# A change to a kernel

A Trainium2 kernel in raw Bass. Each change is traced through the code before it is run; then its result is given, and at the end why.

## The inputs

The reference program's inputs, by name, type and shape:

~~~text
x: float32 [32, 128, 512]
itok_B_0_7: int32 [32]
itok_B_0_8: int32 [32]
condB_tauraws: float32 [32]
cond_256: float32 [32, 128]
condB_bn2: float32 [32]
cond_1024: float32 [32, 512]
condB_zX: float32 [32]
condB_zY: float32 [32]
condB_zR: float32 [32]
L0_cond_weight: float32 [8, 512, 512]
L0_cond_bias: float32 [8, 512]
L1_cond_W1: float32 [10, 512, 128]
L1_cond_b1: float32 [10, 128]
L1_cond_W2: float32 [10, 128, 512]
L1_cond_b2: float32 [10, 512]
L1_cond_gamma: float32 [10, 512]
L1_cond_beta: float32 [10, 512]
L2_cond_tau_ctx: float32 []
L2_cond_Wg: float32 [512, 1024]
L2_cond_bg: float32 [512]
L2_cond_Wn1: float32 [128, 512]
L2_cond_bn1: float32 [128]
L2_cond_Wsoma: float32 [512, 512]
L2_cond_bsoma: float32 [512]
L2_cond_Wtemp: float32 [512, 512]
L2_cond_btemp: float32 [512]
L2_cond_Wout: float32 [512, 512]
L2_cond_gamma: float32 [512]
L2_cond_beta: float32 [512]
~~~

## The kernel

This version passes the check below. Parts that the changes do not touch are left out, as marked.

~~~python
import concourse.bass as bass
from concourse import mybir
from contextlib import ExitStack
def cond_resid_kernel(nc, x, subject, language, tau, wn2, bn2, blend, zx, zy, zr, l0_w, l0_b,
                      l1_w1, l1_b1, l1_w2, l1_b2, l1_gamma, l1_beta, tau_ctx, wg, bg, wn1, bn1,
                      wsoma, bsoma, wtemp, btemp, wout, l2_gamma, l2_beta, out):
    f32, f32r, bf16, i32 = mybir.dt.float32, mybir.dt.float32r, mybir.dt.bfloat16, mybir.dt.int32
    ALU, ACT, AX = mybir.AluOpType, mybir.ActivationFunctionType, mybir.AxisListType
    P = 128
    NB, T, C = x.shape
    NS = l0_w.shape[0]
    NL, _, H1 = l1_w1.shape
    D = tau.shape[0]
    HN = wn1.shape[1]
    CC = C // P
    Q = 8
    NK = T // Q
    KG = P // D
    NG = NK // KG
    QUAD = 32
    EPS = 1e-5
    W_TILES = [(0,), (1, 7), (2, 6), (3, 5), (4,)]
    NW = len(W_TILES)
    assert T == P and D == QUAD and C == 512 and H1 == P and HN == P and NL <= QUAD and NS <= QUAD
    with ExitStack() as ctx:
        def sb(name, shape, dt=f32):
            return ctx.enter_context(nc.sbuf_tensor(name, shape, dt))
        def sem(name):
            return ctx.enter_context(nc.semaphore(name))
        wg_r = sb("wg_r", [P, 2, 2 * CC, C], f32r)
        wsoma_r = sb("wsoma_r", [P, 2, CC, C], f32r)
        wn1_r = sb("wn1_r", [P, 2, CC, HN], f32r)
# ... lines 33 to 39 stand in the diff
        PART_ROW = (0, 2 * QUAD, 3 * QUAD)
        TB = {}
        at = 0
        for name, width in (("b0", C), ("b2", C), ("bg", C), ("bsoma", C),
                            ("btemp", C), ("b1", H1), ("bn1", HN)):
            TB[name] = (at, width)
            at += width
        tables = sb("tables", [P, at], bf16)
# ... lines 48 to 51 left out
        ones = sb("ones", [P, P], bf16)
        subj_hot = sb("subj_hot", [P, NB], bf16)
# ... lines 54 to 57 left out
        neigh = sb("neigh", [P, P])
        decay = sb("decay", [P, NK, D])
        spread = sb("spread", [P, KG, Q])
        blend_n = sb("blend_n", [P, C])
        vj = sb("vj", [P, Q, C], f32r)
        ctx_decay = sb("ctx_decay", [P, CC, T])
        gamma2 = sb("gamma2", [P, C])
        beta2 = sb("beta2", [P, C])
        zt = sb("zt", [P, NB, 4])
        zb = sb("zb", [P, 2, 4])
        bn2_c = sb("bn2_c", [P, 1])
        lo_rows = sb("lo_rows", [P, 1])
        scal = sb("scal", [P, 3])
        ids_sb = sb("ids_sb", [1, 2, NB], i32)
# ... lines 72 to 81 stand in the diff
        work = sb("work", [P, n_work])
# ... lines 83 to 99 stand in the diff
        st_c, mv_c, rs_c = sm[:, 16:22], sm[:, 24:26], sm[:, 28:31]
        prep = [n_table]
        def scratch(width, dt=f32):
            v = work[:, prep[0]:prep[0] + width]
# ... lines 104 to 116 stand in the diff
        e_j_f, p_f, alpha_j, alpha_ctx = scratch(Q), scratch(1), scratch(Q), scratch(1)
# ... lines 118 to 129 stand in the diff
        bank = [ctx.enter_context(nc.psum_tensor(f"bank{i}", [P, C], f32)) for i in range(8)]
        B_XG, B_C, B_A1, B_MOD, B_WG, B_R0, B_A2, B_R1 = bank
        h1_ps, h1T_ps, mt_ps, mn_ps = (B_MOD[:, 0:HN], B_MOD[:, P:2 * P], B_MOD[:, 2 * P:3 * P],
# ... lines 133 to 136 left out
        raw_loaded = [sem(f"raw_loaded_{n}") for n in ("wg_x", "wg_ctx", "wsoma", "wtemp", "wout")]
        wn1_loaded = sem("wn1_loaded")
        hi_made = sem("hi_made")
        lo_made = sem("lo_made")
        lo_made_pool = sem("lo_made_pool")
# ... lines 142 to 162 left out
        vj_lo = sem("vj_lo")
# ... lines 164 to 166 left out
        S = {n: sem(n) for n in ("x_loaded", "w0_loaded", "w1_loaded", "w2_loaded", "gamma_loaded", "beta_loaded",
                                 "out_stored")}
        names = """subj_set lang_set zb_set mix_set
            xT_turned xT_ready l0_done x1_ready x1T_turned x1T_ready h_done h_ready hT_turned hT_ready
            l1_done y_ready st1_ready mv1_ready ve1_ready rs1_ready nm1_ready n1_ready
            ng1_ready xb_ready x2_ready x2T_turned ctx_ready x2hi_ready x2lo_ready ctxhi_ready ctxlo_ready
# ... lines 173 to 179 stand in the diff
        def transfers(b, par):
            return 8 * b + 16 - 8 * par
        def live(b):
            return not isinstance(b, int) or 0 <= b < NB
        def past(b, n):
            return not isinstance(b, int) or b >= n
        def first(i):
            return isinstance(i, int) and i == -2
        def steps(engine, step):
# ... lines 189 to 192 left out
                step(i + 1, 1)
            for i in (NB - 2, NB - 1):
# ... lines 195 to 201 stand in the diff
        ACC_AT = {j: n for n, j in enumerate(j for js in W_TILES for j in js if j)}
        block = ctx.enter_context(nc.Block())
        @block.sync
# ... lines 205 to 214 stand in the diff
                load_matrix(1)
                for dst, src in ((idr[:, 0], subject), (idr[:, 1], language), (zraw[:, 0], zx), (zraw[:, 1], zy), (zraw[:, 2], zr)):
                    sp.dma_start(dst, src.partition_broadcast(P)).then_inc(const2_loaded, 16)
                sp.dma_start(wn1_raw, wn1.rearrange("(a p) h -> p a h", p=P)).then_inc(wn1_loaded, 16)
                load_matrix(2)
# ... lines 220 to 234 stand in the diff
                    if past(b, 1):
                        sp.wait_ge(S["l1_done"], b)
                    sp.dma_start(w2_t[:, :], l1_w2[bass.ds(l_id, 1)].rearrange("l h c -> (l h) c")).then_inc(S["w2_loaded"], 16)
                    if past(b, 1):
                        sp.wait_ge(S["ng1_ready"], b)
                    sp.dma_start(gamma_t[:, :], l1_gamma[bass.ds(l_id, 1)].rearrange("l c -> (l c)").partition_broadcast(P)).then_inc(S["gamma_loaded"], 16)
                    if past(b, 1):
                        sp.wait_ge(S["x2_ready"], b)
                    elif isinstance(b, int) and b == 0:
                        sp.wait_ge(tables_ready, 1)
                    sp.dma_start(xb, l1_beta[bass.ds(l_id, 1)].rearrange("l c -> (l c)").partition_broadcast(P)).then_inc(S["beta_loaded"], 16)
                def store_row(b):
                    sp.wait_ge(S["fin_ready"], b + 1)
                    sp.dma_start(out[bass.ds(b, 1)].rearrange("a t c -> (a t) c"), fin).then_inc(S["out_stored"], 16)
                def step(i, par):
                    if live(i + 2):
# ... lines 251 to 253 left out
                steps(sp, step)
                store_row(NB - 1)
                sp.wait_ge(S["out_stored"], 16 * NB)
        @block.gpsimd
        def _(pool):
            g_ = nc.gpsimd
            g_.memset(ident[:, :], 0.0).then_inc(pool_done, 1)
# ... lines 261 to 279 left out
            for n, value in enumerate((-0.5, EPS, -1.0)):
                g_.memset(scal[:, n:n + 1], value).then_inc(pool_done, 1)
            g_.memset(neigh[:, :], 0.0).then_inc(pool_done, 1)
# ... lines 283 to 290 left out
            def late_constants():
                pool.wait_ge(raw_decay, 2)
                g_.affine_select(out=decay[:, :, :], in_=decay[:, :, :], compare_op=ALU.is_ge, fill=0.0, base=-1,
                                 pattern=[[Q, NK], [0, D]], channel_multiplier=-1).then_inc(pool_done, 1)
                g_.affine_select(out=spread[:, :, :], in_=spread[:, :, :], compare_op=ALU.is_ge, fill=0.0, base=0,
                                 pattern=[[-D, KG], [0, Q]], channel_multiplier=1).then_inc(pool_done, 1)
                pool.wait_ge(pool_done, N_POOL - 1)
                g_.affine_select(out=spread[:, :, :], in_=spread[:, :, :], compare_op=ALU.is_ge, fill=0.0, base=D - 1,
                                 pattern=[[D, KG], [0, Q]], channel_multiplier=-1).then_inc(pool_done, 1)
                pool.wait_ge(pool_done, N_POOL)
                pool.wait_ge(S["lang_set"], 1)
# ... lines 302 to 314 stand in the diff
                at_ = 0
                for j in W_TILES[w]:
                    n = NK * (Q - j)
                    dst = pj[:, 0].rearrange("p (a t) -> p a t", a=CC)[:, :, NK * j:T]
                    src = pj[:, 1 + w % 2, at_:at_ + CC * n].rearrange("p (a t) -> p a t", a=CC)
                    if ACC_AT[j] or past(B, 1):
                        pool.wait_ge(S["acc_ready"], (Q - 1) * B + ACC_AT[j])
                    g_.tensor_tensor(dst, dst, src, ALU.add).then_inc(S["acc_ready"], 1)
                    at_ += CC * n
            def rstd(par_mv, par_rs, n, b):
# ... lines 325 to 328 left out
                g_.tensor_tensor(par_rs[:, 2:3], par_mv[:, 0:1], scal[:, 2:3], ALU.mult).then_inc(S[f"ve{n}_ready"], 1)
                pool.wait_ge(S[f"ve{n}_ready"], b + 1)
                g_.tensor_tensor(par_rs[:, 1:2], par_rs[:, 0:1], scal[:, 0:1], ALU.pow).then_inc(S[f"rs{n}_ready"], 1)
                pool.wait_ge(S[f"rs{n}_ready"], b + 1)
                g_.tensor_tensor(par_rs[:, 2:3], par_rs[:, 2:3], par_rs[:, 1:2], ALU.mult).then_inc(S[f"nm{n}_ready"], 1)
            def step(i, par):
                A, B, Cr = i + 2, i + 1, i
                if live(A):
                    if past(A, 1):
                        pool.wait_ge(S["l0_done"], A)
                    g_.tensor_copy(subj_rows[:, :], subj_hot[:, bass.ds(A, 1)].to_broadcast([P, T])).then_inc(S["subj_set"], 1)
                    if past(A, 1):
                        pool.wait_ge(S["l1_done"], A)
# ... lines 342 to 347 stand in the diff
                        pool.wait_ge(S["x3_ready"], B - 1)
                    g_.tensor_tensor(x2b[:, 1 - par], x2, beta2[:, :], ALU.add).then_inc(S["x2b_ready"], 1)
                    pool.wait_ge(S["ctxhi_ready"], B + 1)
                    g_.tensor_tensor(ctxh[:, 1], ctxT, ctxh[:, 0].bitcast(f32), ALU.subtract).then_inc(S["ctxlo_ready"], 1)
                if live(Cr):
                    if past(Cr, 2):
                        pool.wait_ge(S["fin_ready"], Cr - 1)
                    g_.tensor_copy(zb[:, par], zt[:, bass.ds(Cr, 1), :].rearrange("p a z -> p (a z)")).then_inc(S["zb_set"], 1)
                    pool.wait_ge(S["zb_set"], Cr + 1)
                    if past(Cr, 1):
                        pool.wait_ge(S["lap_done"], Cr)
                    g_.tensor_tensor(mixt, neigh[:, :], zb[:, par, 1:2].to_broadcast([P, P]), ALU.mult).then_inc(S["mix_set"], 1)
                    g_.tensor_tensor(mixi, ident[:, :], zb[:, par, 0:1].to_broadcast([P, P]), ALU.mult).then_inc(S["mix_set"], 1)
                    pool.wait_ge(S["mix_set"], 3 * Cr + 2)
                    g_.tensor_tensor(mix, mixt, mixi, ALU.add).then_inc(S["mix_set"], 1)
                if live(B):
                    pool.wait_ge(S["ghi_ready"], B + 1)
                    g_.tensor_tensor(gh[:, 1], g, gh[:, 0].bitcast(f32), ALU.subtract).then_inc(S["glo_ready"], 1)
                    for w in range(1, NW - 1):
                        add_terms(B, w)
                if live(A):
                    pool.wait_ge(S["beta_loaded"], 16 * (A + 1))
                    pool.wait_ge(S["x1_ready"], A + 1)
                    g_.tensor_tensor(xb, xb, x1, ALU.add).then_inc(S["xb_ready"], 1)
# ... lines 372 to 375 left out
                if live(Cr):
                    pool.wait_ge(S["n2_ready"], Cr + 1)
                    g_.tensor_tensor(x3, x3, gamma2[:, :], ALU.mult).then_inc(S["ng2_ready"], 1)
                    pool.wait_ge(S["ng2_ready"], Cr + 1)
                    g_.tensor_tensor(x3, x3, x2b[:, par], ALU.add).then_inc(S["x3_ready"], 1)
# ... lines 381 to 386 stand in the diff
                    add_terms(B, NW - 1)
            steps(pool, step)
        @block.scalar
        def _(act):
            a_ = nc.scalar
# ... lines 392 to 398 left out
                    act.dma_start(work[0:src.shape[0], o:o + w], src).then_inc(rows_loaded, 16)
            def hi_parts(n):
# ... lines 401 to 407 stand in the diff
            a_.activation(wn1_r[:, 0], wn1_raw, ACT.Copy).then_inc(wn1_hi, 1)
            hi_parts(2)
            act.wait_ge(const_loaded, N_CONST * 16)
            a_.activation(wn2_t[:, :].rearrange("p (r d) -> p r d", r=KG), wn2_raw.unsqueeze(1).to_broadcast([P, KG, D]), ACT.Copy).then_inc(wn1_hi, 1)
            a_.activation(lnat2, lnat, ACT.Abs).then_inc(achain, 1)
            act.wait_ge(achain, 1)
            a_.activation(lnat2, lnat2, ACT.Exp, scale=-1.0).then_inc(achain, 1)
            act.wait_ge(achain, 2)
            a_.activation(lnat2, lnat2, ACT.Ln, bias=1.0).then_inc(achain, 1)
            hi_parts(3)
            act.wait_ge(blend_shift, 1)
            a_.activation(bl_t, bl_t, ACT.Exp).then_inc(blend_exp, 1)
            act.wait_ge(expo_ready, 1)
            a_.activation(decay[:, :, :], decay[:, :, :], ACT.Exp).then_inc(raw_decay, 1)
# ... lines 422 to 427 stand in the diff
                for j in range(Q):
                    act.wait_ge(vj_full, j + 1)
                    a_.activation(vj[:, j], vtmp[:, j % 2], ACT.Copy).then_inc(vj_hi, 1)
            def step(i, par):
                A, B, Cr = i + 2, i + 1, i
                if live(B):
                    act.wait_ge(S["ctx_ready"], B + 1)
                    if past(B, 1):
                        act.wait_ge(S["wg_done"], B)
                    a_.activation(ctxh[:, 0], ctxT, ACT.Copy).then_inc(S["ctxhi_ready"], 1)
                if live(B):
                    act.wait_ge(S["h1_done"], B + 1)
                    if past(B, 1):
                        act.wait_ge(S["h1T_turned"], B)
                    a_.activation(h1, h1_ps, ACT.Gelu).then_inc(S["h1_ready"], 1)
                if live(Cr):
# ... lines 444 to 449 stand in the diff
                if live(B):
                    act.wait_ge(S["h1T_turned"], B + 1)
                    if past(B, 1):
                        act.wait_ge(S["mod_done"], B)
# ... lines 454 to 464 stand in the diff
                        act.wait_ge(S["m_ready"], B)
                    a_.activation(mt, mt_ps, ACT.Tanh, bias=bn2_c[:, :], scale=0.5).then_inc(S["mt_ready"], 1)
# ... lines 467 to 472 stand in the diff
                    act.wait_ge(S["sgT_turned"], Cr + 1)
                    if past(Cr, 1):
                        act.wait_ge(S["out_done"], Cr)
                    a_.activation(sgh[:, 0], B_C[:, :], ACT.Copy).then_inc(S["sgT_ready"], 1)
                if live(B):
                    act.wait_ge(S["gT_turned"], B + 1)
                    if past(B, 1):
                        act.wait_ge(S["p_ready"], NW * B)
                    a_.activation(gT.rearrange("p (a q k) -> p a q k", a=CC, q=Q),
                                  B_XG[:, :].rearrange("p (a k q) -> p a q k", a=CC, q=Q), ACT.Copy).then_inc(S["gT_ready"], 1)
                    act.wait_ge(S["amat_ready"], B + 1)
                    if past(B, 1):
                        act.wait_ge(S["state_done"], NG * B)
# ... lines 486 to 498 stand in the diff
                    a_.activation(h, B_A1[:, 0:H1], ACT.Relu).then_inc(S["h_ready"], 1)
                if live(A):
# ... lines 501 to 503 left out
                    a_.activation(hT, B_A1[:, H1:2 * H1], ACT.Copy).then_inc(S["hT_ready"], 1)
                if live(Cr):
# ... lines 506 to 512 stand in the diff
                    a_.activation(x3, B_C[:, :], ACT.Identity, scale=rs_c[:, 1:2], bias=rs_c[:, 2:3]).then_inc(S["n2_ready"], 1)
                if live(A):
                    act.wait_ge(S["nm1_ready"], A + 1)
                    if past(A, 1):
                        act.wait_ge(S["x2_ready"], A)
# ... lines 518 to 523 stand in the diff
                if live(A):
                    act.wait_ge(S["x2T_turned"], A + 1)
                    if past(A, 1):
                        act.wait_ge(S["soma_done"], A)
                    a_.activation(x2h[:, 0], B_XG[:, :], ACT.Copy).then_inc(S["x2hi_ready"], 1)
                if live(B):
                    act.wait_ge(S["spread_done"], NG * (B + 1))
                    if live(A):
                        act.wait_ge(S["h_done"], A + 1)
                    if past(B, 1):
                        act.wait_ge(S["tn_turned"], B)
# ... lines 535 to 542 stand in the diff
        def _(dve):
            v_ = nc.vector
            v_.memset(work[0:QUAD, 0:n_table], 0.0).then_inc(rows_zeroed, 1)
            done = [0]
            def link(ins):
                ins.then_inc(dchain, 1)
                done[0] += 1
                dve.wait_ge(dchain, done[0])
            def lo_parts(n):
# ... lines 552 to 558 stand in the diff
            link(v_.memset(tables[QUAD:2 * QUAD, :], 0.0))
            lo_parts(0)
            lo_parts(1)
            dve.wait_ge(rows_loaded, 7 * 16)
            for part in range(3):
                rows = slice(PART_ROW[part], PART_ROW[part] + QUAD)
                if part:
                    before = slice(PART_ROW[part - 1], PART_ROW[part - 1] + QUAD)
                    link(v_.tensor_tensor(work[rows, 0:n_table], work[before, 0:n_table], tables[before, :], ALU.subtract))
                link(v_.tensor_copy(tables[rows, :], work[rows, 0:n_table]))
            dve.wait_ge(wn1_hi, 1)
            link(v_.tensor_tensor(wn1_r[:, 1], wn1_raw, wn1_r[:, 0].bitcast(f32), ALU.subtract))
# ... lines 571 to 588 left out
            v_.tensor_tensor(bl_t, bl_ps, bl_m.unsqueeze(2).to_broadcast([P, CC, D]), ALU.subtract).then_inc(blend_shift, 1)
# ... lines 590 to 592 left out
            for r in range(KG):
                v_.tensor_tensor(bl_rep[:, :, r], bl_t, bl_m.unsqueeze(2).to_broadcast([P, CC, D]), ALU.mult).then_inc(blend_soft, 1)
# ... lines 595 to 600 left out
            link(v_.tensor_scalar(decay[:, :, :], e_decay, 0.0, None, ALU.max))
            link(v_.tensor_tensor(decay[:, :, :], decay[:, :, :],
                                  lnat[:, 0:D].unsqueeze(1).to_broadcast([P, NK, D]), ALU.mult))
# ... lines 604 to 606 left out
            dve.wait_ge(achain, 5)
            link(v_.tensor_scalar(ctx_decay[:, :, :], ctx_decay[:, :, :], alpha_ctx, None, ALU.mult))
# ... lines 609 to 621 stand in the diff
                v_.bn_stats(st, src).then_inc(S[f"st{n}_ready"], 1)
                dve.wait_ge(S[f"st{n}_ready"], b + 1)
# ... lines 624 to 632 left out
            def chunk_terms(B, w):
                dve.wait_ge(S["w_done"], NW * B + w + 1)
                if w == 0:
                    if past(B, 1):
                        dve.wait_ge(S["temp_ready"], B)
# ... lines 638 to 643 stand in the diff
                    n = NK * (Q - j)
                    cols = slice(at_, at_ + CC * n)
                    ins = v_.tensor_tensor(pj[:, slot, cols].rearrange("p (a t) -> p a t", a=CC),
                                           ring[(w + 1) % 2][:, cols].rearrange("p (a t) -> p a t", a=CC),
                                           gT.rearrange("p (a t) -> p a t", a=CC)[:, :, 0:n], ALU.mult)
                    at_ += CC * n
                ins.then_inc(S["p_ready"], 1)
            def step(i, par):
                A, B, Cr = i + 2, i + 1, i
                if live(Cr):
                    dve.wait_ge(S["tn_turned"], Cr + 1)
                    dve.wait_ge(S["acc_ready"], (Q - 1) * (Cr + 1))
                    if past(Cr, 1):
                        dve.wait_ge(S["gate_done"], Cr)
                    v_.tensor_tensor(tempT.rearrange("p (a k q) -> p a k q", a=CC, q=Q),
                                     B_C[:, :].rearrange("p (a k q) -> p a k q", a=CC, q=Q),
# ... lines 660 to 668 stand in the diff
                    dve.wait_ge(S["m_ready"], B + 1)
                    v_.tensor_scalar(msh[:, :], m, lo_rows[:, :], None, ALU.mult).then_inc(S["msh_ready"], 1)
                    dve.wait_ge(S["msh_ready"], B + 1)
                    v_.tensor_tensor(ms[:, :].rearrange("p (q k) -> p q k", q=Q), m.rearrange("p (k q) -> p q k", q=Q),
                                     msh[:, :].bitcast(f32).rearrange("p (k q) -> p q k", q=Q), ALU.subtract).then_inc(S["ms_ready"], 1)
                    dve.wait_ge(S["tg_ready"], B + 1)
                    v_.scalar_tensor_tensor(g, g, 1.0, x2, ALU.add, ALU.mult).then_inc(S["g_ready"], 1)
                if live(Cr):
                    dve.wait_ge(S["sgT_ready"], Cr + 1)
                    v_.tensor_tensor(sgh[:, 1], B_C[:, :], sgh[:, 0].bitcast(f32), ALU.subtract).then_inc(S["sgTlo_ready"], 1)
                if live(B):
# ... lines 680 to 682 left out
                    v_.tensor_tensor(amat.rearrange("p (k d) -> p k d", d=D), decay[:, :, :],
                                     mn_ps[:, 0:D].unsqueeze(1).to_broadcast([P, NK, D]), ALU.mult).then_inc(S["amat_ready"], 1)
                if live(B):
                    dve.wait_ge(S["gT_ready"], B + 1)
                    chunk_terms(B, 0)
                    dve.wait_ge(S["amathi_ready"], B + 1)
                    v_.tensor_tensor(amath[:, 1], amat, amath[:, 0].bitcast(f32), ALU.subtract).then_inc(S["amatlo_ready"], 1)
# ... lines 690 to 692 left out
                if live(A):
                    dve.wait_ge(S["l0_done"], A + 1)
# ... lines 695 to 697 left out
                    v_.tensor_tensor(x1, B_A2[:, :], x_sb, ALU.add).then_inc(S["x1_ready"], 1)
                if first(i):
                    late_constants(1)
# ... lines 701 to 713 stand in the diff
                if live(A):
                    dve.wait_ge(S["y_ready"], A + 1)
                    stats(y, st_a, 1, A)
                if live(B):
                    chunk_terms(B, NW - 1)
# ... lines 719 to 723 left out
                if first(i):
                    dve.wait_ge(pool_done, N_POOL)
                    dve.wait_ge(vj_lo, Q)
                    dve.wait_ge(lo_made, CC * 4)
                    dve.wait_ge(lo_made_pool, CC)
                    dve.wait_ge(wn1_hi, 2)
                if live(A):
                    dve.wait_ge(S["n1_ready"], A + 1)
                    dve.wait_ge(S["gamma_loaded"], 16 * (A + 1))
                    v_.tensor_tensor(n1, n1, gamma_t[:, :], ALU.mult).then_inc(S["ng1_ready"], 1)
# ... lines 734 to 738 left out
                    v_.tensor_tensor(x2, n1, xb, ALU.add).then_inc(S["x2_ready"], 1)
# ... lines 740 to 742 left out
                if live(A):
                    dve.wait_ge(S["x2hi_ready"], A + 1)
                    v_.tensor_tensor(x2h[:, 1], B_XG[:, :], x2h[:, 0].bitcast(f32), ALU.subtract).then_inc(S["x2lo_ready"], 1)
# ... lines 746 to 751 stand in the diff
                    dve.wait_ge(S["lap_done"], Cr + 1)
                    dve.wait_ge(S["nb_ready"], Cr + 1)
                    dve.wait_ge(S["nbe_ready"], Cr + 1)
# ... lines 755 to 762 stand in the diff
        def _(pe):
            mm = nc.tensor.matmul
            def turn(dst, src, n=CC):
                for a in range(n):
                    ins = nc.tensor.transpose(dst[:, a * P:(a + 1) * P], src[:, a * P:(a + 1) * P], ident[:, :])
                return ins
            def whole(dst, lhs, rhs, blocks=range(CC), start=False):
                for a in blocks:
                    ins = mm(dst, lhs[:, a * P:(a + 1) * P], rhs[:, a], start=(start and a == 0), stop=(a == CC - 1))
                return ins
            def split_hi(dst, lhs, rhs, first=0, blocks=range(CC), start=False):
                for a in blocks:
                    for part in range(2):
                        ins = mm(dst, lhs[0][:, a * P:(a + 1) * P], rhs[:, part, first + a],
                                 start=(start and a + part == 0), stop=False)
                return ins
            def split_lo(dst, lhs, rhs, first=0, blocks=range(CC), stop=False):
                for a in blocks:
                    ins = mm(dst, lhs[1][:, a * P:(a + 1) * P], rhs[:, 0, first + a], start=False, stop=(stop and a == CC - 1))
                return ins
            def split(dst, lhs, rhs, first=0, blocks=range(CC), stop=False):
# ... lines 784 to 789 stand in the diff
            for a in range(CC):
                ins = nc.tensor.transpose(bank[2][:, a * D:(a + 1) * D], bl_raw[0:D, a * P:(a + 1) * P], ident[0:D, 0:D])
            ins.then_inc(blend_turned, 1)
            pe.wait_ge(blend_soft, KG)
            for a in range(CC):
                ins = nc.tensor.transpose(bank[3][:, a * P:(a + 1) * P], bl_rep[:, a].rearrange("p r d -> p (r d)"), ident[:, :])
            ins.then_inc(blend_back, 1)
            pe.wait_ge(tables_ready, 1)
            def chunk_weights(B, w):
# ... lines 799 to 802 left out
                if w >= 2:
                    pe.wait_ge(S["p_ready"], NW * B + w - 1)
# ... lines 805 to 807 left out
                for j in W_TILES[w]:
                    n = NK * (Q - j)
                    for a in range(CC):
                        ins = mm(ring[(1 + w) % 2][:, at_ + a * n:at_ + (a + 1) * n], vj[:, j, a * P:(a + 1) * P],
# ... lines 812 to 814 left out
            def state(B, s_):
# ... lines 816 to 821 left out
                for a_part, g_part in ((0, 0), (0, 1), (1, 0)):
                    ins = mm(state_bank[s_][:, :], amath[:, a_part, s_ * P:(s_ + 1) * P], gh[:, g_part],
                             start=(a_part + g_part == 0), stop=(a_part == 1))
                ins.then_inc(S["state_done"], 1)
            def soma_part(B, blocks):
                if blocks[0] == 0:
                    mm(B_MOD[:, :], ones[:, :], table("bsoma"), start=True, stop=False)
                ins = split(B_MOD[:, :], x2_parts, wsoma_r, blocks=blocks, stop=True)
                if blocks[-1] == CC - 1:
                    ins.then_inc(S["soma_done"], 1)
            def spread_states(B):
                pe.wait_ge(S["u_ready"], NG * (B + 1))
                for s_ in range(NG):
                    ins = mm(B_WG[s_ * QUAD:(s_ + 1) * QUAD, :], spread[:, :, :].rearrange("p k q -> p (k q)"), u[:, s_],
                             start=True, stop=True, tile_position=(0, s_ * QUAD))
                    ins.then_inc(S["spread_done"], 1)
            def step(i, par):
# ... lines 839 to 855 left out
                if live(Cr):
# ... lines 857 to 860 left out
                    split_lo(B_C[:, :], temp_parts, wtemp_r, stop=True).then_inc(S["gate_done"], 1)
                if live(B):
                    pe.wait_ge(S["h1_ready"], B + 1)
                    nc.tensor.transpose(h1T_ps, h1, ident[:, :]).then_inc(S["h1T_turned"], 1)
                if live(A):
# ... lines 866 to 868 left out
                    turn(B_A1, x_sb).then_inc(S["xT_turned"], 1)
                if live(B):
                    pe.wait_ge(S["ctxhi_ready"], B + 1)
                    pe.wait_ge(S["ctxlo_ready"], B + 1)
                    split(B_WG[:, :], ctx_parts, wg_r, CC, range(2))
                    pe.wait_ge(S["h1T_ready"], B + 1)
                    mm(mt_ps, wn2_t[:, :], h1T, start=True, stop=True).then_inc(S["mod_done"], 1)
                    split(B_WG[:, :], ctx_parts, wg_r, CC, range(2, CC), stop=True).then_inc(S["wg_done"], 1)
                if live(Cr):
                    pe.wait_ge(S["sg_ready"], Cr + 1)
                    turn(B_C, sg).then_inc(S["sgT_turned"], 1)
                if live(B):
# ... lines 881 to 899 stand in the diff
                        chunk_weights(B, a - 2)
                if live(Cr):
                    pe.wait_ge(S["sgTlo_ready"], Cr + 1)
                    split_hi(B_C[:, :], sg_parts, wout_r, blocks=(0, 1), start=True)
                if live(B):
                    chunk_weights(B, 2)
                if live(A):
                    pe.wait_ge(S["x1_ready"], A + 1)
                    turn(B_A1, x1).then_inc(S["x1T_turned"], 1)
                if live(Cr):
                    split_hi(B_C[:, :], sg_parts, wout_r, blocks=(2, 3))
                if live(B):
                    chunk_weights(B, 3)
                if live(A):
# ... lines 914 to 917 left out
                    whole(B_A1[:, 0:H1], actT, w1_t).then_inc(S["h_done"], 1)
# ... lines 919 to 977 left out
~~~

## The check

Each version is built for the chip and then run in the instruction-level simulator with its race detector on. The run must end, and the outputs must be finite and agree with the reference within bounds. A version can fail by a data race, a semaphore race, a deadlock, NaN or inf, wrong values, a read of memory that it has not written, or a refusal by the build. The simulator fills memory that was never written with NaN and refuses most reads of bytes that still belong to an earlier tile.

## Change 1, to the kernel above

~~~diff
--- before.py
+++ after.py
@@ -33,7 +33,8 @@
         wtemp_r = sb("wtemp_r", [P, 2, CC, C], f32r)
         wout_r = sb("wout_r", [P, 2, CC, C], f32r)
         wn2_t = sb("wn2_t", [P, P])
-        w0_t = sb("w0_t", [P, CC, C])
+        w0_land = sb("w0_land", [P, CC // 2, C])
+        w0_r = sb("w0_r", [P, 2, CC, C], f32r)
         w1_t = sb("w1_t", [P, CC, H1])
         w2_t = sb("w2_t", [P, C])
         gamma_t = sb("gamma_t", [P, C])
@@ -72,10 +73,10 @@
         n_work = 0
         plan = {}
         for name, width in (("actT", C), ("x1", C), ("h", H1), ("hT", H1), ("y", C),
-                            ("n1", C), ("xb", C), ("x2", C), ("ctxT", C), ("g", C), ("gT", C), ("h1", HN),
+                            ("xb", C), ("x2", C), ("h1", HN),
                             ("h1T", HN), ("mt", T), ("m", T), ("pj", 3 * C),
                             ("u", NG * C), ("tempT", C), ("soma", C),
-                            ("x3", C), ("x2b", 2 * C), ("sq", C), ("nb", C), ("fin", C),
+                            ("x3", C), ("x2b", 2 * C), ("nb", C),
                             ("mix", P), ("mixt", P), ("mixi", P), ("small", 64), ("x", C)):
             plan[name] = (n_work, width)
             n_work += width
@@ -83,17 +84,22 @@
         def buf(name):
             o, w = plan[name]
             return work[:, o:o + w]
-        x_sb, fin = buf("x"), buf("fin")
-        actT, x1, h, hT, y, n1, xb, x2 = (buf(n) for n in ("actT", "x1", "h", "hT", "y", "n1", "xb", "x2"))
-        ctxT, g, gT, h1, h1T, mt, m = (buf(n) for n in ("ctxT", "g", "gT", "h1", "h1T", "mt", "m"))
+        x_sb = buf("x")
+        actT, x1, h, hT, y, xb, x2 = (buf(n) for n in ("actT", "x1", "h", "hT", "y", "xb", "x2"))
+        n1 = y
+        h1, h1T, mt, m = (buf(n) for n in ("h1", "h1T", "mt", "m"))
         pj = buf("pj").rearrange("p (w c) -> p w c", w=3)
         u = buf("u").rearrange("p (a c) -> p a c", a=NG)
         tempT, soma, x3 = (buf(n) for n in ("tempT", "soma", "x3"))
         amat = u[:, NG - 1]
         tn = actT
         sg = tempT
+        gT = tempT
+        g = soma
+        ctxT = pj[:, 2]
         x2b = buf("x2b").rearrange("p (a c) -> p a c", a=2)
-        sq, nb = buf("sq"), buf("nb")
+        nb = buf("nb")
+        sq, fin = x3, nb
         mix, mixt, mixi = buf("mix"), buf("mixt"), buf("mixi")
         sm = buf("small")
         st_a, mv_a, rs_a = sm[:, 0:6], sm[:, 8:10], sm[:, 12:15]
@@ -104,13 +110,16 @@
             prep[0] += width
             assert prep[0] <= plan["small"][0]
             return v.bitcast(dt) if dt is not f32 else v
-        raw = scratch(3 * CC * C).rearrange("p (s a c) -> p s a c", s=3, a=CC)
+        raw = scratch(2 * CC * C).rearrange("p (s a c) -> p s a c", s=2, a=CC)
         lnat, lnat2 = scratch(D + 2), scratch(D + 2)
         zraw = scratch(3 * NB).rearrange("p (z b) -> p z b", z=3)
         idr = scratch(2 * NB, i32).rearrange("p (z b) -> p z b", z=2)
         idf = scratch(2 * NB).rearrange("p (z b) -> p z b", z=2)
-        wn1_raw, wn2_raw, bl_raw = scratch(CC * HN).rearrange("p (a h) -> p a h", a=CC), scratch(D), scratch(C)
-        e_decay = scratch(NK * D, i32).rearrange("p (k d) -> p k d", k=NK)
+        wn1_raw, wn2_raw = scratch(CC * HN).rearrange("p (a h) -> p a h", a=CC), scratch(D)
+        early = scratch(2 * C)
+        e_decay = early[:, 0:NK * D].bitcast(i32).rearrange("p (k d) -> p k d", k=NK)
+        bl_raw = early[:, C:2 * C]
+        vtmp = early.rearrange("p (s c) -> p s c", s=2)
         e_spread = scratch(Q * KG, i32).rearrange("p (k q) -> p k q", q=Q)
         e_spread_f = scratch(Q * KG).rearrange("p (k q) -> p k q", q=Q)
         e_j, e_p = scratch(Q, i32), scratch(1, i32)
@@ -118,12 +127,12 @@
         bl_m = scratch(CC)
         bl_t = scratch(CC * D).rearrange("p (a d) -> p a d", a=CC)
         bl_rep = scratch(CC * KG * D).rearrange("p (a r d) -> p a r d", a=CC, r=KG)
-        vtmp = scratch(2 * C).rearrange("p (s c) -> p s c", s=2)
         x2h = sb("x2h", [P, 2, C], f32r)
         ctxh = sb("ctxh", [P, 2, C], f32r)
         temph = sb("temph", [P, 2, C], f32r)
         sgh = ctxh
         gh = temph
+        xh = temph
         amath = sb("amath", [P, 2, C], f32r)
         ms = sb("ms", [P, T], f32r)
         msh = sb("msh", [P, T], f32r)
@@ -173,7 +182,7 @@
             h1_done h1_ready h1T_turned h1T_ready mod_done mt_ready m_ready msh_ready ms_ready mn_turned
             amat_ready wg_done tg_ready g_ready gT_turned gT_ready w_done p_ready acc_ready soma_done
             soma_ready state_done u_ready spread_done tn_ready tn_turned temp_ready x2b_ready gate_done gate_ready sg_ready
-            temphi_ready templo_ready sgTlo_ready ghi_ready glo_ready amathi_ready amatlo_ready
+            temphi_ready templo_ready sgTlo_ready ghi_ready glo_ready xTlo_ready w0hi_ready w0lo_ready amathi_ready amatlo_ready
             sgT_turned sgT_ready out_done st2_ready mv2_ready ve2_ready rs2_ready nm2_ready n2_ready
             ng2_ready x3_ready sq_ready nb_ready nbe_ready lap_done lap_ready fin_ready""".split()
         S.update({n: sem(n) for n in names})
@@ -195,7 +204,7 @@
                 step(i, i % 2)
         MATRICES = [(wg[0:C], wg_r[:, :, 0:CC], 1.0), (wg[C:2 * C], wg_r[:, :, CC:2 * CC], 1.0),
                     (wsoma, wsoma_r, 1.0), (wtemp, wtemp_r, 1.0), (wout, wout_r, 0.5)]
-        BY_POOL = 3
+        BY_POOL = 2
         N_CONST = 8
         N_CONST2 = 5
         N_POOL = 6 + 4 + 3
@@ -205,10 +214,13 @@
         def _(sp):
             with nc.allow_non_contiguous_dma(reason="small constant rows and columns"):
                 def load_matrix(n):
-                    if n >= 3:
-                        sp.wait_ge(hi_made, CC * (n - 2))
-                        sp.wait_ge(lo_made, CC * (n - 2))
-                    sp.dma_start(raw[:, n % 3], MATRICES[n][0].rearrange("(a p) c -> p a c", p=P)).then_inc(raw_loaded[n], 16)
+                    if n >= 2:
+                        sp.wait_ge(hi_made, CC * (n - 1))
+                        if n - 2 == BY_POOL:
+                            sp.wait_ge(lo_made_pool, CC)
+                        else:
+                            sp.wait_ge(lo_made, CC * (n - 1))
+                    sp.dma_start(raw[:, n % 2], MATRICES[n][0].rearrange("(a p) c -> p a c", p=P)).then_inc(raw_loaded[n], 16)
                 sp.dma_start(ids_sb[0:1, 0, :], subject.rearrange("(a b) -> a b", a=1)).then_inc(ids_loaded, 16)
                 sp.dma_start(ids_sb[0:1, 1, :], language.rearrange("(a b) -> a b", a=1)).then_inc(ids_loaded, 16)
                 load_matrix(0)
@@ -220,15 +232,20 @@
                 load_matrix(3)
                 load_matrix(4)
                 sp.wait_ge(ids_loaded, 2 * 16)
+                def load_w0(b, half, s_id):
+                    if half or past(b, 1):
+                        sp.wait_ge(S["w0hi_ready"], 2 * b + half)
+                        sp.wait_ge(S["w0lo_ready"], 2 * b + half)
+                    blocks = slice(half * P * CC // 2, (half + 1) * P * CC // 2)
+                    sp.dma_start(w0_land[:, :, :], l0_w[bass.ds(s_id, 1), blocks].rearrange("s (a p) c -> p (s a) c", p=P)).then_inc(S["w0_loaded"], 16)
                 def load_row(b):
                     s_id = sp.value_load(ids_sb[0:1, 0, bass.ds(b, 1)], min_val=0, max_val=NS - 1)
                     l_id = sp.value_load(ids_sb[0:1, 1, bass.ds(b, 1)], min_val=0, max_val=NL - 1)
-                    if past(b, 1):
-                        sp.wait_ge(S["l0_done"], b)
-                    sp.dma_start(w0_t[:, :, :], l0_w[bass.ds(s_id, 1)].rearrange("s (a p) c -> p (s a) c", p=P)).then_inc(S["w0_loaded"], 16)
+                    load_w0(b, 0, s_id)
                     if past(b, 1):
                         sp.wait_ge(S["x1_ready"], b)
                     sp.dma_start(x_sb, x[bass.ds(b, 1)].rearrange("a t c -> (a t) c")).then_inc(S["x_loaded"], 16)
+                    load_w0(b, 1, s_id)
                     if past(b, 1):
                         sp.wait_ge(S["h_done"], b)
                     sp.dma_start(w1_t[:, :, :], l1_w1[bass.ds(l_id, 1)].rearrange("l (a p) h -> p (l a) h", p=P)).then_inc(S["w1_loaded"], 16)
@@ -302,13 +319,12 @@
                 for j in range(Q):
                     pool.wait_ge(vj_hi, j + 1)
                     g_.tensor_tensor(vj[P // 2:P, j], vtmp[P // 2:P, j % 2], vj[P // 2:P, j].bitcast(f32), ALU.subtract).then_inc(vj_lo, 1)
-                pool.wait_ge(vj_lo, Q)
-                for a in range(CC):
-                    parts = MATRICES[BY_POOL][1]
-                    pool.wait_ge(hi_made, CC * BY_POOL + a + 1)
-                    g_.tensor_tensor(parts[:, 1, a], raw[:, BY_POOL % 3, a], parts[:, 0, a].bitcast(f32), ALU.subtract).then_inc(lo_made_pool, 1)
             pool.wait_ge(pool_done, n_done)
             assert n_done == N_POOL - 3
+            for a in range(CC):
+                parts = MATRICES[BY_POOL][1]
+                pool.wait_ge(hi_made, CC * BY_POOL + a + 1)
+                g_.tensor_tensor(parts[:, 1, a], raw[:, BY_POOL % 2, a], parts[:, 0, a].bitcast(f32), ALU.subtract).then_inc(lo_made_pool, 1)
             pool.wait_ge(tables_ready, 1)
             def add_terms(B, w):
                 pool.wait_ge(S["p_ready"], NW * B + w + 1)
@@ -342,6 +358,7 @@
                     g_.tensor_copy(lang_rows[:, :], lang_hot[:, bass.ds(A, 1)].to_broadcast([P, T])).then_inc(S["lang_set"], 1)
                 if first(i):
                     late_constants()
+                    pool.wait_ge(vj_lo, Q)
                 if live(B):
                     pool.wait_ge(S["x2_ready"], B + 1)
                     if past(B, 2):
@@ -381,6 +398,7 @@
                     pool.wait_ge(S["x3_ready"], Cr + 1)
                     if past(Cr, 1):
                         pool.wait_ge(S["lap_ready"], Cr)
+                        pool.wait_ge(S["out_stored"], 16 * Cr)
                     g_.tensor_tensor(nb[:, 1:C - 1], x3[:, 0:C - 2], x3[:, 2:C], ALU.add).then_inc(S["nb_ready"], 1)
                     g_.tensor_tensor(nb[:, 0:C:C - 1], x3[:, 1:C - 1:C - 3], x3[:, 1:C - 1:C - 3], ALU.add).then_inc(S["nbe_ready"], 1)
                 if live(B):
@@ -401,7 +419,7 @@
                 act.wait_ge(raw_loaded[n], 16)
                 _, parts, factor = MATRICES[n]
                 for a in range(CC):
-                    a_.activation(parts[:, 0, a], raw[:, n % 3, a], ACT.Copy, scale=factor).then_inc(hi_made, 1)
+                    a_.activation(parts[:, 0, a], raw[:, n % 2, a], ACT.Copy, scale=factor).then_inc(hi_made, 1)
             hi_parts(0)
             hi_parts(1)
             act.wait_ge(wn1_loaded, 16)
@@ -422,6 +440,12 @@
             a_.activation(spread[:, :, :], e_spread_f, ACT.Exp, scale=lnat[:, D:D + 1]).then_inc(raw_decay, 1)
             a_.activation(alpha_j, e_j_f, ACT.Exp, scale=lnat[:, D:D + 1]).then_inc(achain, 1)
             a_.activation(alpha_ctx, lnat[:, D + 1:D + 2], ACT.Exp).then_inc(achain, 1)
+            def w0_hi(b, half):
+                act.wait_ge(S["w0_loaded"], 32 * b + 16 * half + 16)
+                if past(b, 1):
+                    act.wait_ge(S["l0_done"], b)
+                a_.activation(w0_r[:, 0, half * CC // 2:(half + 1) * CC // 2], w0_land[:, :, :], ACT.Copy).then_inc(S["w0hi_ready"], 1)
+            w0_hi(0, 0)
             act.wait_ge(tables_ready, 1)
             def late_constants():
                 hi_parts(4)
@@ -444,6 +468,9 @@
                     act.wait_ge(S["temp_ready"], Cr + 1)
                     act.wait_ge(S["state_done"], NG * (Cr + 1))
                     a_.activation(temph[:, 0], tempT, ACT.Copy).then_inc(S["temphi_ready"], 1)
+                if live(A):
+                    w0_hi(A, 1)
+                if live(Cr):
                     act.wait_ge(S["gate_done"], Cr + 1)
                     act.wait_ge(S["templo_ready"], Cr + 1)
                     a_.activation(sg, B_C[:, :], ACT.Tanh, scale=0.5).then_inc(S["gate_ready"], 1)
@@ -454,11 +481,9 @@
                     a_.activation(h1T, h1T_ps, ACT.Copy).then_inc(S["h1T_ready"], 1)
                 if live(A):
                     act.wait_ge(S["xT_turned"], A + 1)
-                    if past(A, 1):
-                        act.wait_ge(S["h_done"], A)
-                    if past(A, 2):
-                        act.wait_ge(S["tn_turned"], A - 1)
-                    a_.activation(actT, B_A1[:, :], ACT.Copy).then_inc(S["xT_ready"], 1)
+                    if live(Cr):
+                        act.wait_ge(S["gate_done"], Cr + 1)
+                    a_.activation(xh[:, 0], B_A1[:, :], ACT.Copy).then_inc(S["xT_ready"], 1)
                 if live(B):
                     act.wait_ge(S["mod_done"], B + 1)
                     if past(B, 1):
@@ -467,6 +492,8 @@
                     act.wait_ge(S["wg_done"], B + 1)
                     if past(B, 1):
                         act.wait_ge(S["glo_ready"], B)
+                    if live(Cr):
+                        act.wait_ge(S["sg_ready"], Cr + 1)
                         act.wait_ge(S["gT_turned"], B)
                     a_.activation(g, B_WG[:, :], ACT.Tanh, scale=0.5).then_inc(S["tg_ready"], 1)
                 if live(Cr):
@@ -486,13 +513,18 @@
                         act.wait_ge(S["gate_done"], B)
                     a_.activation(amath[:, 0], amat, ACT.Copy).then_inc(S["amathi_ready"], 1)
                     act.wait_ge(S["g_ready"], B + 1)
+                    if live(A):
+                        act.wait_ge(S["l0_done"], A + 1)
                     a_.activation(gh[:, 0], g, ACT.Copy).then_inc(S["ghi_ready"], 1)
                 if first(i):
                     late_constants()
                 if live(A):
                     act.wait_ge(S["x1T_turned"], A + 1)
-                    act.wait_ge(S["l0_done"], A + 1)
+                    if live(Cr):
+                        act.wait_ge(S["tn_turned"], Cr + 1)
                     a_.activation(actT, B_A1[:, :], ACT.Copy).then_inc(S["x1T_ready"], 1)
+                    if live(A + 1):
+                        w0_hi(A + 1, 0)
                     act.wait_ge(S["h_done"], A + 1)
                     if past(A, 1):
                         act.wait_ge(S["hT_turned"], A)
@@ -506,7 +538,7 @@
                     act.wait_ge(S["nm2_ready"], Cr + 1)
                     act.wait_ge(S["out_done"], Cr + 1)
                     if past(Cr, 1):
-                        act.wait_ge(S["sq_ready"], Cr)
+                        act.wait_ge(S["fin_ready"], Cr)
                         act.wait_ge(S["nbe_ready"], Cr)
                         act.wait_ge(S["nb_ready"], Cr)
                         act.wait_ge(S["lap_done"], Cr)
@@ -518,6 +550,7 @@
                     a_.activation(n1, y, ACT.Identity, scale=rs_a[:, 1:2], bias=rs_a[:, 2:3]).then_inc(S["n1_ready"], 1)
                 if live(B):
                     act.wait_ge(S["soma_done"], B + 1)
+                    act.wait_ge(S["glo_ready"], B + 1)
                     if past(B, 1):
                         act.wait_ge(S["sg_ready"], B)
                     a_.activation(soma, B_MOD[:, :], ACT.Gelu).then_inc(S["soma_ready"], 1)
@@ -535,8 +568,9 @@
                     a_.activation(tn, B_WG[:, :], ACT.Copy).then_inc(S["tn_ready"], 1)
                 if live(Cr):
                     act.wait_ge(S["x3_ready"], Cr + 1)
-                    if past(Cr, 1):
-                        act.wait_ge(S["fin_ready"], Cr)
+                    act.wait_ge(S["lap_done"], Cr + 1)
+                    act.wait_ge(S["nb_ready"], Cr + 1)
+                    act.wait_ge(S["nbe_ready"], Cr + 1)
                     a_.activation(sq, x3, ACT.Square).then_inc(S["sq_ready"], 1)
             steps(act, step)
         @block.vector
@@ -552,7 +586,7 @@
                 _, parts, factor = MATRICES[n]
                 for a in range(CC):
                     dve.wait_ge(hi_made, CC * n + a + 1)
-                    v_.scalar_tensor_tensor(parts[:, 1, a], raw[:, n % 3, a], factor, parts[:, 0, a].bitcast(f32),
+                    v_.scalar_tensor_tensor(parts[:, 1, a], raw[:, n % 2, a], factor, parts[:, 0, a].bitcast(f32),
                                             ALU.mult, ALU.subtract).then_inc(lo_made, 1)
             for r in range(KG):
                 link(v_.memset(lo_rows[r * D:(r + 1) * D, :], float(r % 2)))
@@ -609,13 +643,18 @@
             dve.wait_ge(blend_copied, 1)
             v_.memset(ctx_decay[:, :, 0:1], 0.0).then_inc(tables_ready, 1)
             dve.wait_ge(tables_ready, 1)
+            def w0_lo(b, half):
+                dve.wait_ge(S["w0hi_ready"], 2 * b + half + 1)
+                blocks = slice(half * CC // 2, (half + 1) * CC // 2)
+                v_.tensor_tensor(w0_r[:, 1, blocks], w0_land[:, :, :], w0_r[:, 0, blocks].bitcast(f32), ALU.subtract).then_inc(S["w0lo_ready"], 1)
+            w0_lo(0, 0)
             def late_constants(half):
                 for j in ((0, 1, 2, 3, 4, 5), (6, 7))[half]:
                     if j >= 2:
                         dve.wait_ge(vj_lo, j - 1)
                     v_.tensor_scalar(vtmp[:, j % 2], blend_n[:, :], alpha_j[:, j:j + 1], None, ALU.mult).then_inc(vj_full, 1)
                     if j == 1:
-                        lo_parts(2)
+                        lo_parts(3)
                 if half:
                     lo_parts(4)
             def stats(src, st, n, b):
@@ -638,6 +677,8 @@
                 elif w > 2 or past(B, 1):
                     before = sum(len(js) for js in W_TILES[1:w - 1]) if w > 2 else sum(len(js) for js in W_TILES[1:NW - 2 + w]) - (Q - 1)
                     dve.wait_ge(S["acc_ready"], (Q - 1) * B + before)
+                if w == 1:
+                    dve.wait_ge(S["ctxlo_ready"], B + 1)
                 slot = 0 if w == 0 else 1 + w % 2
                 at_ = 0
                 for j in W_TILES[w]:
@@ -660,9 +701,15 @@
                                      pj[:, 0].rearrange("p (a q k) -> p a k q", a=CC, q=Q), ALU.add).then_inc(S["temp_ready"], 1)
                     dve.wait_ge(S["temphi_ready"], Cr + 1)
                     v_.tensor_tensor(temph[:, 1], tempT, temph[:, 0].bitcast(f32), ALU.subtract).then_inc(S["templo_ready"], 1)
+                if live(A):
+                    w0_lo(A, 1)
+                if live(Cr):
                     dve.wait_ge(S["gate_ready"], Cr + 1)
                     dve.wait_ge(S["soma_ready"], Cr + 1)
                     v_.scalar_tensor_tensor(sg, sg, 1.0, soma, ALU.add, ALU.mult).then_inc(S["sg_ready"], 1)
+                if live(A):
+                    dve.wait_ge(S["xT_ready"], A + 1)
+                    v_.tensor_tensor(xh[:, 1], B_A1[:, :], xh[:, 0].bitcast(f32), ALU.subtract).then_inc(S["xTlo_ready"], 1)
                 if live(B):
                     dve.wait_ge(S["mt_ready"], B + 1)
                     v_.tensor_scalar(m, mt, 0.25, 0.5, ALU.mult, ALU.add).then_inc(S["m_ready"], 1)
@@ -701,13 +748,15 @@
                 if live(B):
                     for w in range(2, NW - 1):
                         chunk_terms(B, w)
+                if live(A + 1):
+                    w0_lo(A + 1, 0)
                 if live(Cr):
                     dve.wait_ge(S["out_done"], Cr + 1)
                     stats(B_C[:, :], st_c, 2, Cr)
                 if live(A):
                     dve.wait_ge(S["l1_done"], A + 1)
                     if past(A, 1):
-                        dve.wait_ge(S["n1_ready"], A)
+                        dve.wait_ge(S["x2_ready"], A)
                     v_.tensor_tensor(y, B_A2[:, :], x1, ALU.add).then_inc(S["y_ready"], 1)
                 if live(Cr):
                     aggregate(st_c, mv_c, 2)
@@ -746,6 +795,7 @@
                     if past(A, 1):
                         dve.wait_ge(S["ctxlo_ready"], A)
                         dve.wait_ge(S["ctxhi_ready"], A)
+                        dve.wait_ge(S["acc_ready"], (Q - 1) * (A - 1) + sum(len(js) for js in W_TILES[1:NW - 1]))
                     v_.tensor_tensor_scan(ctxT, ctx_decay[:, :, :].rearrange("p a t -> p (a t)"), B_XG[:, :], 0.0,
                                           ALU.mult, ALU.add).then_inc(S["ctx_ready"], 1)
                 if live(Cr):
@@ -755,8 +805,6 @@
                     v_.scalar_tensor_tensor(nb, nb, zb[:, par, 2:3], B_C[:, :], ALU.mult, ALU.add).then_inc(S["lap_ready"], 1)
                     dve.wait_ge(S["lap_ready"], Cr + 1)
                     dve.wait_ge(S["sq_ready"], Cr + 1)
-                    if past(Cr, 1):
-                        dve.wait_ge(S["out_stored"], 16 * Cr)
                     v_.scalar_tensor_tensor(fin, sq, zb[:, par, 3:4], nb, ALU.mult, ALU.add).then_inc(S["fin_ready"], 1)
             steps(dve, step)
         @block.tensor
@@ -784,6 +832,7 @@
                 split_hi(dst, lhs, rhs, first, blocks)
                 return split_lo(dst, lhs, rhs, first, blocks, stop)
             sg_parts, temp_parts = (sgh[:, 0], sgh[:, 1]), (temph[:, 0], temph[:, 1])
+            x_parts = xh[:, 0], xh[:, 1]
             x2_parts, ctx_parts = (x2h[:, 0], x2h[:, 1]), (ctxh[:, 0], ctxh[:, 1])
             pe.wait_ge(ident_ready, 1)
             pe.wait_ge(const_loaded, N_CONST * 16)
@@ -881,19 +930,19 @@
                     pe.wait_ge(S["m_ready"], B + 1)
                     nc.tensor.transpose(mn_ps, m, ident[:, :]).then_inc(S["mn_turned"], 1)
                 if live(A):
-                    pe.wait_ge(S["xT_ready"], A + 1)
-                    pe.wait_ge(S["w0_loaded"], 16 * (A + 1))
+                    pe.wait_ge(S["xTlo_ready"], A + 1)
+                    pe.wait_ge(S["w0lo_ready"], 2 * (A + 1))
                     pe.wait_ge(S["subj_set"], A + 1)
                     if past(A, 1):
                         pe.wait_ge(S["y_ready"], A)
                     mm(B_A2[:, :], subj_rows[:, :], table("b0"), start=True, stop=False)
-                    whole(B_A2[:, :], actT, w0_t, (0,))
+                    split(B_A2[:, :], x_parts, w0_r, blocks=(0,))
                 if live(B):
                     pe.wait_ge(S["g_ready"], B + 1)
                     turn(B_XG, g).then_inc(S["gT_turned"], 1)
                 for a in range(1, CC):
                     if live(A):
-                        ins = whole(B_A2[:, :], actT, w0_t, (a,))
+                        ins = split(B_A2[:, :], x_parts, w0_r, blocks=(a,), stop=True)
                         if a == CC - 1:
                             ins.then_inc(S["l0_done"], 1)
                     if live(B) and a > 1:
~~~

### Trace

Step 1, inventory in diff order.
- `w0_t` becomes `w0_land` (half of w0, f32) and `w0_r` (hi/lo, f32r).
- `plan` loses n1, ctxT, g, gT, sq and fin. New aliases: n1=y, gT=tempT, g=soma, ctxT=pj[:,2], sq=x3, fin=nb.
- `raw` goes from 3 slots to 2. `early` is shared by e_decay, bl_raw and vtmp. xh=temph.
- New semaphores: xTlo_ready, w0hi_ready, w0lo_ready. BY_POOL goes from 3 to 2.
- SP: `load_matrix` waits and `load_w0` halves. Pool: matrix-2 lo parts move earlier, a `vj_lo` wait moves, and an out_stored wait is added.
- ACT: `w0_hi`, xh, and new waits on g, gh, actT, n2, soma and sq.
- DVE: `w0_lo`, `lo_parts(3)`, xTlo, and waits on the w=1 products, y and the scan; the out_stored wait is gone.
- PE: `split` on x_parts and w0_r.

Step 2, space. NK=16, KG=4, NG=4. Removed from work: six buffers of 512 words, 3072 words. Added: w0_land 1024 plus w0_r 4096 minus w0_t 2048, which is 3072 words. The net is zero. In the new plan x2 ends at 2816, pj covers 3328–4864, u 4864–6912, tempT to 7424, soma to 7936, and small starts at 10368. The printed scratch starts at 2816 (n_table) and ends near 9283+7·NB, under the assertion for ordinary NB.

Step 3, raw with two slots. Can a load overwrite a slot still being read? Load 2 waits hi_made 4 and lo_made 4 (matrix 0). Load 3 waits 8 and 8. Load 4 has n-2 = 2 = BY_POOL, so it waits hi_made 12 and lo_made_pool 4. DVE makes lo of 0, 1, 3 and 4, which is 16, matching `lo_made, CC * 4`. Pool's matrix-2 loop needs hi_made 9 to 12 from `hi_parts(2)`, which precedes every tables_ready wait on ACT. This closes without a cycle.

Step 4, `early`. Does vtmp overwrite a live e_decay or bl_raw? DVE itself reads e_decay in `link(v_.tensor_scalar(decay...` before tables_ready. PE reads bl_raw before `blend_turned`, upstream of the DVE softmax. vtmp is written later, so both are dead.

Step 5, ctxT = pj[:,2]. Slot 1+w%2 puts w=1 and w=3 there. The first write of w=1 waits `ctxlo_ready, B + 1`, which follows ctxhi. The scan waits 7(A-1)+6, so pool's w=3 addition of the previous row is complete. In step -2 the scan overwrites raw slot 0, block 3, but DVE has already waited lo_made 16 and lo_made_pool 4. Ordered.

Step 6, g = soma and gT = tempT. g waits sg_ready Cr+1, the last soma reader. soma waits glo_ready B+1, and ACT has waited gT_turned B+1 earlier. gT is written after ACT's sgT_turned Cr+1 wait and p_ready NW·B. The next tempT waits acc_ready 7(Cr+1), which follows every product. The moved `gT_turned, B` line sits under live(Cr), the same rows as past(B,1). These all hold.

Step 7, xh = temph = gh. temph(Cr), then gate_done Cr+1, then xh(A), then xTlo, then l0_done A+1, then gh(B), then state_done, then the next temph. Each arrow is a printed wait, except those into gate_done and state_done, where PE's waits fall in left-out lines. B_A1 is read by DVE for xTlo after `xT_ready`, so ACT and DVE do not share that bank in time; PE's x1 turn follows x1_ready, hence l0_done.

Step 8, nb = fin and sq = x3. Pool waits out_stored 16·Cr before nb. Square waits lap_done, nb_ready and nbe_ready of the same row before overwriting x3, and n2 waits fin_ready Cr. y waits x2_ready A, so n1 has been consumed. No unordered pair appears.

Step 9, the w0 pipeline in the first trips. SP row b issues half 0 and half 1, 32 counts per row. ACT `w0_hi(0, 0)` waits 16; DVE `w0_lo(0, 0)` waits w0hi_ready 1; SP half 1 waits both at 1. In step -2, `w0_hi(0, 1)` waits 32. Then `if live(A + 1): w0_hi(A + 1, 0)` with A=0 runs `w0_hi(1, 0)`: it waits 32+16 = 48 and l0_done 1. SP issues row 1's half 0 in its step -1 after w0hi_ready 2 and w0lo_ready 2, both made in step -2. SP's own step -2 ends on waits that do not need the blocked ACT. The first trips run.

Step 10, the w0 pipeline in the last trips. Which rows exist for A+1 = i+3? The driver ends with `for i in (NB - 2, NB - 1):`, preceded by a pair loop closing with `step(i + 1, 1)`; its header is left out. The steps must cover every row, so the last step of that pair loop is NB-3. There A = NB-1 is the last row, and A+1 = NB does not exist. `live` is `not isinstance(b, int) or 0 <= b < NB`: for a run-time loop index it returns True without a bounds test. The literal parity arguments 0/1 and the `isinstance` tests in `live` and `past` indicate a run-time index. The two peeled steps make lookahead i+2 safe, since i ≤ NB-3 gives i+2 ≤ NB-1; lookahead i+3 is not covered.

Step 11, following that step. ACT's body emits `w0_hi(A + 1, 0)`, and on the step i=NB-3 it waits `S["w0_loaded"], 32 * b + 16 * half + 16` with b=NB, which is 32·NB+16. SP issues two loads of 16 per row for rows 0 to NB-1, 32·NB in all; in the tail `live(i + 2)` receives the integer NB and is False. For NB=8 the wait is 272 against a maximum of 256. No other printed line increments w0_loaded. ACT stops before `act.wait_ge(S["h_done"], A + 1)` and the Relu of row NB-1. DVE's `w0_lo(A + 1, 0)` likewise waits w0hi_ready 2·NB+1, while at most 2·NB can be made.

Step 12, could something excuse it? A Python `range` loop would give integers and `live(NB)` would be False, but then the guards would have no purpose. An NB of 2 would leave the pair loop empty. Neither is shown by the printed lines. No bounds clamp exists on the wait value.

Step 13, weighing. The buffer aliases, slot reuse and new operands close, mostly on printed waits, so no race or value fault is found ahead of the hang. The added one-row-further lookahead asks for row NB in the final step of the run-time loop, on every schedule. ACT and DVE then wait for counts that nothing supplies, and PE, Pool and SP stop behind them. The forecast is a deadlock; the remaining doubt is the unseen loop header and NB.

Verdict before the run: it deadlocks (chance of passing: 10 in 100).

### Result

The version deadlocked.

~~~text
DeadlockException: Deadlock detected!
simulate(): machine quiescent with 13 timeline(s) still parked — deadlock:
  The program has branches, so an instruction said to be still to come may never run.
  Core 0: ACT is stuck at I-1443 (EventSemaphore, just before kernel.py:447): w0_loaded (Sem136) is 1024 and must be >= 1040. Everything found on this core that adds to it has run; SP I-404 (DMACopy, kernel.py:240) is the last in program order.
  Core 0: PL is stuck at I-885 (EventSemaphore, just before kernel.py:344): mv2_ready (Sem218) is 29 and must be >= 30. DVE I-2079 (BNStatsAggregate, kernel.py:666) adds 1 on each pass of its loop, and DVE is stuck in that loop at I-2210; 3 more instructions would add to it.
  Core 0: SP is stuck at I-432 (DMACopy, kernel.py:265): fin_ready (Sem230) is 29 and must be >= 30. DVE I-2131 (TensorScalarPtr, kernel.py:808) adds 1 on each pass of its loop, and DVE is stuck in that loop at I-2210; 3 more instructions would add to it.
  Core 0: DVE is stuck a
~~~

## Trying a fix

Steps 10 and 11 found it. With the message's ACT line, 1024 = 32·NB gives NB = 32, and 1040 = 32·32+16 is row 32's half 0. DVE's `w0_lo(A + 1, 0)` has the same slip. Both calls need to move one step later, under `live(A)`.

~~~diff
--- before.py
+++ after.py
@@ -455,4 +455,6 @@
             def step(i, par):
                 A, B, Cr = i + 2, i + 1, i
+                if live(A) and past(A, 1):
+                    w0_hi(A, 0)
                 if live(B):
                     act.wait_ge(S["ctx_ready"], B + 1)
@@ -524,6 +526,4 @@
                         act.wait_ge(S["tn_turned"], Cr + 1)
                     a_.activation(actT, B_A1[:, :], ACT.Copy).then_inc(S["x1T_ready"], 1)
-                    if live(A + 1):
-                        w0_hi(A + 1, 0)
                     act.wait_ge(S["h_done"], A + 1)
                     if past(A, 1):
@@ -692,4 +692,6 @@
             def step(i, par):
                 A, B, Cr = i + 2, i + 1, i
+                if live(A) and past(A, 1):
+                    w0_lo(A, 0)
                 if live(Cr):
                     dve.wait_ge(S["tn_turned"], Cr + 1)
@@ -749,6 +751,4 @@
                     for w in range(2, NW - 1):
                         chunk_terms(B, w)
-                if live(A + 1):
-                    w0_lo(A + 1, 0)
                 if live(Cr):
                     dve.wait_ge(S["out_done"], Cr + 1)
~~~

Row 0 keeps its early half; rows 1 to NB-1 make half 0 at the head of their own step, so no wait names row NB. SP's half 1 load now waits for work of the same step, yet ACT and DVE need only SP's half 0 there, so no cycle closes. The l0_done wait still protects `w0_r`. The remaining risk is the tail steps and final values, which the deadlock hid, and the left-out lines of SP's step. Chance of passing: 85 in 100.

The patched version passed the check.

The run confirms the cure: all rows finish, the peeled steps included, which the deadlock had hidden; the version was not run on a chip. No order is added beyond the moved waits. Row A+1's half 0 is no longer split within the step before, so that overlap is given up; row 0 keeps it. "Both calls need to move" is too strong: by the code, peeling one more pair of steps off the end of the pair loop would also bound i+3. The two head hunks were not tested apart.

## Why change 1 failed

`live` returns True for any index that is not an `int`, so a run-time index is bounded only by the steps peeled off its loop. Two are peeled at its end, which covers i+2 and not i+3. Before the change the printed calls reached at most A = i+2, and PE waited for `w0_loaded` itself under `live(A)`. The rule comes from the code. A chip would hang too: the Trainium skill's page on debugging hangs names unsatisfiable semaphore waits as a cause.

The trace in hindsight. The forecast was right, and steps 10 and 11 decided it. Step 10 rested on a left-out loop header. The message settles that doubt and both of step 12's: it speaks of "each pass of its loop", and NB is 32, not 2. Step 9's finding that the lookahead works in the first trips agrees with fin_ready reaching 29. In step 2 the scratch end 9283+7·NB is 9507, below 10368. The trace named no second fault, and the patched version showed none: its pass agrees with the findings of steps 3 to 8 on slots and aliases.

To carry over. When a change makes a software-pipelined loop reach one row further ahead, evaluate its guard at the last run-time trip, where a Python-level test that returns True for any index that is not an `int` lets every run-time index through, and compare the wait there with the total that the producer can add.
